# A change to a kernel

A Trainium2 kernel in raw Bass. Each change is traced through the code before it is run; then its result is given, and at the end why.

## The inputs

From the reference program:

~~~python
kernel_name = 'mk_audio_tower_d1_tok_audfeat1024_r4_d98b23'
~~~

The reference program's inputs, by name, type and shape:

~~~text
x: float32 [32, 750, 256]
L0_attn_Wq: float32 [256, 256]
L0_attn_Wk: float32 [256, 256]
L0_attn_Wv: float32 [256, 256]
L0_attn_Wb: float32 [256, 4]
L0_attn_conv_q_w: float32 [256, 4]
L0_attn_conv_k_w: float32 [256, 4]
L0_attn_conv_v_w: float32 [256, 4]
L0_attn_fir_short_w: float32 [4, 64, 3]
L0_attn_fir_long_w: float32 [4, 64, 63]
L0_attn_mlp_w1: float32 [288, 512]
L0_attn_mlp_b1: float32 [512]
L0_attn_mlp_w2: float32 [512, 16]
L0_attn_mlp_b2: float32 [16]
L0_attn_gate_log_temp: float32 [4]
L0_attn_o_norm_w: float32 [64]
L0_attn_Wo: float32 [256, 256]
L0_ffn_proj_w: float32 [6, 256]
L0_ffn_anchors: float32 [6, 6]
L0_ffn_routing_temp: float32 []
L0_ffn_w1: float32 [6, 256, 128]
L0_ffn_w2: float32 [6, 128, 256]
~~~

## The kernel

This version passes the check below. Parts that the changes do not touch are left out, as marked.

~~~python
from contextlib import ExitStack
import concourse.bass as bass
from concourse import mybir
F32 = mybir.dt.float32
ALU = mybir.AluOpType
ACT = mybir.ActivationFunctionType
AX = mybir.AxisListType
P = 128
D = 256
HALF = D // P
SEG, STEP = 256, 2
BLK = 3
T = BLK * P
NH, DH = 4, 64
# ... lines 15 to 32 left out
    def now(self, it, k=None):
        return self.sem, (it + self.primed) * self.per + (self.per if k is None else k)
    def before(self, it, back=1):
# ... lines 36 to 38 left out
def audio_tower(nc, x, w, out):
    NB = x.shape[0]
    NSYS = NB * NM * NQ // P
    with ExitStack() as ctx:
        def sem(name):
            return ctx.enter_context(nc.semaphore(name))
        def banks():
            return [c.enter_context(nc.psum_tensor(f"bank{n}", [P, 512], F32)) for n in range(8)]
# ... lines 47 to 60 left out
        def sb(name, shape):
            return ctx.enter_context(nc.sbuf_tensor(name, shape, F32))
# ... lines 63 to 93 left out
def first_phase(nc, x, w, shared, v_all):
    NB, dram, bank, ident, upper, expanded = (shared[k] for k in ("NB", "dram", "bank", "ident", "upper", "expanded"))
    with ExitStack() as c:
        def sb(name, shape):
            return c.enter_context(nc.sbuf_tensor(name, shape, F32))
# ... lines 99 to 102 left out
        loaded = c.enter_context(nc.semaphore("p1_weights"))
# ... lines 104 to 200 left out
        with nc.Block() as block:
# ... lines 202 to 212 left out
            def _(sp):
                for n, name in enumerate(("Wq", "Wk", "Wv")):
                    sp.dma_start(wqkv[:, :, n * D:(n + 1) * D],
                                 w[name].rearrange("(a p) n -> p a n", a=HALF)).then_inc(loaded, 16)
                    sp.dma_start(convw[:, n * HALF:(n + 1) * HALF, :],
                                 w[f"conv_{name[1]}_w"].rearrange("(a p) k -> p a k", a=HALF)).then_inc(loaded, 16)
                sp.wait_ge(started, 2)
                sp.dma_start(wb[:, :, 2 * NH:], w["Wb"].rearrange("(a p) n -> p a n", a=HALF)).then_inc(loaded, 16)
                sp.dma_start(firw[:, :, :], w["fir_short_w"].rearrange("(a g) v k -> (g v) a k", a=HALF)).then_inc(loaded, 16)
                sp.dma_start(flw[:, :, :], w["fir_long_w"].rearrange("(a g) v k -> (g v) a k", a=HALF)).then_inc(loaded, 16)
                sp.wait_ge(loaded, 16 * 9)
                sp.wait_ge(setup, 5)
                sp.dma_start(dram["taps"].rearrange("(a p) n -> p a n", a=HALF), flr[:, :, :]).then_inc(loaded, 16)
                sp.wait_ge(loaded, 16 * 10)
            @block.gpsimd
            def _(pool):
# ... lines 229 to 231 left out
                pool.wait_ge(loaded, 16 * 9)
# ... lines 233 to 694 left out
def third_phase_weights(nc, ctx):
    def sb(name, shape):
        return ctx.enter_context(nc.sbuf_tensor(name, shape, F32))
# ... lines 698 to 710 left out
    loaded = ctx.enter_context(nc.semaphore("p3_weights"))
    return dict(w1g=w1g, w1s=w1s, b1g=b1g, w2g=w2g, b2g=b2g, wo=wo, onw=onw, router=router, anchors=anchors,
                rclip=rclip, w1e=w1e, w2e=w2e, itemp=itemp, loaded=loaded)
def load_third_phase_weights(nc, sp, w, tail):
    def load(dst, src):
        sp.dma_start(dst, src).then_inc(tail["loaded"], 16)
# ... lines 717 to 733 left out
def second_phase(nc, shared, v_all):
# ... lines 735 to 737 left out
    with ExitStack() as c:
        def sb(name, shape):
            return c.enter_context(nc.sbuf_tensor(name, shape, F32))
# ... lines 741 to 832 left out
def third_phase(nc, w, out, shared, tail):
    NB, dram, bank, ident, upper = (shared[k] for k in ("NB", "dram", "bank", "ident", "upper"))
    with ExitStack() as c:
        def sb(name, shape):
            return c.enter_context(nc.sbuf_tensor(name, shape, F32))
# ... lines 838 to 841 left out
        loaded = tail["loaded"]
# ... lines 843 to 861 left out
        ta = sb("ta", [P, BLK * D])
# ... lines 863 to 925 left out
        fsw_ready, vw_ready = signal("fsw_ready"), signal("vw_ready")
# ... lines 927 to 954 left out
        with nc.Block() as block:
            @block.sync
            def _(sp):
# ... lines 958 to 965 left out
                sp.wait_ge(loaded, 16 * 20)
            @block.scalar
            def _(act):
                act.wait_ge(loaded, 16 * 20)
# ... lines 970 to 997 left out
        with nc.Block() as block:
# ... lines 999 to 1027 left out
            def _(pe):
# ... lines 1029 to 1044 left out
                def merge_a(n):
                    pe.wait_ge(loaded, 1)
# ... lines 1047 to 1053 left out
                def merge_b(n):
                    pe.wait_ge(loaded, 1)
# ... lines 1056 to 1058 left out
                            u22 = UF[f + SC:f + 2 * SC, m, f + SC:f + 2 * SC]
                            mm = pe.matmul(bank[f // DH][f:f + SC, m * SC:(m + 1) * SC],
                                           P1[f + SC:f + 2 * SC, m, :], u22, start=True, stop=True, skip_group_check=True)
                            if f == 0:
                                mm = pe.matmul(bank[0][SC:2 * SC, m * SC:(m + 1) * SC], u22, P1[SC:2 * SC, m, :],
                                               start=True, stop=True, skip_group_check=True)
                    mm.then_inc(u12_ready.sem, 1)
                def merge_c(n):
                    pe.wait_ge(loaded, 1)
                    pe.wait_ge(*u12_copied.now(n))
                    for m in range(NM):
                        mm = pe.matmul(bank[m // 6][DH:P, (m % 6) * DH:(m % 6 + 1) * DH],
                                       ATM[0:DH, m, P + DH:2 * P], TL[0:DH, m, :], start=True, stop=True, skip_group_check=True)
                    mm.then_inc(p1b_ready.sem, 1)
                def merge_d(n):
                    pe.wait_ge(loaded, 1)
                    pe.wait_ge(*p1b_copied.now(n))
                    for m in range(NM):
                        mm = pe.matmul(bank[m // 6][0:DH, (m % 6) * DH:(m % 6 + 1) * DH],
                                       P1B[DH:P, m, :], UF[DH:P, m, DH:P], start=True, stop=True, skip_group_check=True)
                    mm.then_inc(u12b_ready.sem, 1)
                def kb_state(n, s, b):
                    kbT = chans(pa[s], KBT)
                    cols = slice(b * P, (b + 1) * P)
                    pe.wait_ge(*s_copied.now(n, b))
                    pe.wait_ge(*d_ready.now(n, b))
                    for h in range(NH):
                        mm = pe.matmul(bank[h % 2][:, (h // 2) * DH:(h // 2 + 1) * DH],
                                       kbT[head_rows(h), h // 2, cols], S[head_rows(h), h // 2, :], start=True, stop=True)
                    mm.then_inc(r_ready.sem, 1)
                def q_state(n, s, b):
                    qT = chans(pa[s], QT)
                    cols = slice(b * P, (b + 1) * P)
                    pe.wait_ge(*r_copied.now(n, b))
                    for h in range(NH):
                        pe.matmul(bank[h % 2][:, P + (h // 2) * DH:P + (h // 2 + 1) * DH],
                                  qT[head_rows(h), h // 2, cols], S[head_rows(h), h // 2, :],
                                  start=(h < 2), stop=False, skip_group_check=True)
                def updates(n, b, e=None, k=None):
                    if b == 0:
                        pe.wait_ge(*u12b_copied.now(n))
                    if k is not None:
                        pe.wait_ge(*acc_done.now(e, BLK * k))
                    for h in range(NH):
                        mm = pe.matmul(bank[2][:, h * DH:(h + 1) * DH], UF[:, even_heads_first(b, h), :],
                                       R[:, h, :] if b else VB[:, h, :], start=True, stop=True)
                    mm.then_inc(w_ready.sem, 1)
                def state_update(n, s, b, e=None, k=None):
                    ktok = toks(pa[s], KTOK)
                    if k is not None:
                        pe.wait_ge(*he_ready.now(e, k + 1))
                    pe.wait_ge(*w_copied.now(n, b + 1))
                    for h in range(NH):
                        mm = pe.matmul(bank[6][head_rows(h), T + (h // 2) * DH:T + (h // 2 + 1) * DH],
                                       ktok[:, b, h * DH:(h + 1) * DH], W[:, h, :], start=True, stop=True)
                    mm.then_inc(s_ready.sem, 1)
                def outputs(n, b):
                    if b == 0:
                        pe.wait_ge(*u12b_copied.now(n))
                    pe.wait_ge(*w_copied.now(n, b + 1))
                    for h in range(NH):
                        mm = pe.matmul(bank[h % 2][:, P + (h // 2) * DH:P + (h // 2 + 1) * DH],
                                       ATM[:, even_heads_first(b, h), 0:P], W[:, h, :],
# ... lines 1122 to 1127 stand in the diff
                        mm = pe.transpose(bank[3][0:GATE_S, b * P:(b + 1) * P],
                                          SG[:, b, :, :, :].rearrange("p r m h -> p (r m h)"), ident[:, :])
                    mm.then_inc(sgT_ready.sem, 1)
                def gate_x(s, m):
                    for a in range(HALF):
                        pe.matmul(mlp_bank[m][:, 0:T], w1g[:, a, m * P:(m + 1) * P], chans(pb[s], XNT)[:, a, :], start=(a == 0), stop=False)
                def gate_s(m):
                    pe.matmul(mlp_bank[m][:, 0:T], w1s[:, m * P:(m + 1) * P], SGT[:, :], start=False, stop=True)\
                        .then_inc(mlp_ready.sem, 1)
                def gate_out(it):
                    pe.wait_ge(*g1_ready.now(it))
                    for m in range(MC):
                        mm = pe.matmul(bank[5][0:4 * NH, 0:T], w2g[:, m, :], GH[:, m, :], start=(m == 0), stop=(m == MC - 1))
                    mm.then_inc(lT_ready.sem, 1)
                def transpose_logits(it):
                    pe.wait_ge(loaded, 1)
                    pe.wait_ge(*lT_copied.now(it))
                    for b in range(BLK):
                        mm = pe.transpose(bank[4][:, b * 4 * NH:(b + 1) * 4 * NH], LT[:, b * P:(b + 1) * P], ident[0:4 * NH, 0:4 * NH])
                    mm.then_inc(logits_ready.sem, 1)
                def transpose_mixture(it, s):
                    pe.wait_ge(*on_ready.now(it))
                    for a in range(HALF):
                        for b in range(BLK):
                            m = b * NH + a * 2
                            mm = pe.transpose(bank[3 + a][:, b * P:(b + 1) * P],
                                              DL[s][:, m:m + 2, :].rearrange("p m d -> p (m d)"), ident[:, :])
                        mm.then_inc(onT_ready.sem, 1)
                def project_out(it):
                    pe.wait_ge(*onT0_copied.now(it))
                    pe.wait_ge(*onT1_copied.now(it))
                    for b in range(BLK):
                        for a in range(HALF):
                            mm = pe.matmul((bank[5], bank[3])[b // 2][:, (b % 2) * D:(b % 2 + 1) * D], ONT[:, a, b * P:(b + 1) * P],
                                           wo[:, a, :], start=(a == 0), stop=(a == HALF - 1))
                    mm.then_inc(wo_ready.sem, 1)
                def transpose_y(e):
                    pe.wait_ge(*y_ready.now(e))
                    for a in range(HALF):
                        for b in range(BLK):
                            mm = pe.transpose(bank[4 + a][:, b * P:(b + 1) * P],
                                              y[:, b * D + a * P:b * D + (a + 1) * P], ident[:, :])
                        mm.then_inc(yT_ready.sem, 1)
                def route(e):
                    pe.wait_ge(*yT0_copied.now(e))
                    pe.wait_ge(*yT1_copied.now(e))
                    for a in range(HALF):
                        mm = pe.matmul(bank[3][0:ND, 0:T], router[:, a, :], YT[:, a, :], start=(a == 0), stop=(a == HALF - 1))
                    mm.then_inc(z_ready.sem, 1)
                def transpose_q(e):
                    pe.wait_ge(loaded, 1)
                    pe.wait_ge(*acc_done.before(e))
                    pe.wait_ge(*q_ready.now(e))
                    for b in range(BLK):
                        mm = pe.transpose(bank[7][:, b * ND:(b + 1) * ND], qT_[:, b * P:(b + 1) * P], ident[0:ND, 0:ND])
                    mm.then_inc(qtok_ready.sem, 1)
                def hidden(e, k, n=None, b=None):
                    if b is not None:
                        pe.wait_ge(*s_copied.now(n, b + 1))
                    if k:
                        pe.wait_ge(*he_ready.now(e, k))
                    else:
                        pe.wait_ge(*he_ready.before(e))
# ... lines 1191 to 1198 left out
                        pe.wait_ge(*acc_done.now(e, BLK * k))
                    else:
                        pe.wait_ge(*route_step.now(e, 1))
                    for b in range(BLK):
                        mm = pe.matmul(expert_bank(b), HE[k % 2][:, b * P:(b + 1) * P], w2e[:, k, :], start=True, stop=True)
                    mm.then_inc(eo_ready.sem, 1)
                def body(n=None, it=None, e=None, s=0, npair=None, ipair=None):
                    o = 1 - s
                    have_n, have_it, have_e = n is not None, it is not None, e is not None
                    if have_n:
                        pe.wait_ge(*pa_loaded[o].now(npair))
                        products(n, o, 0)
                        products(n, o, 1)
                        products(n, o, 2)
                        products(n, o, 3)
                    if have_e:
                        transpose_y(e)
                    if have_n:
                        products(n, o, 4)
                        pe.wait_ge(*vb_ready.now(n))
                        products(n, o, 5)
                    if have_e:
                        route(e)
                        hidden(e, 0)
                    if have_it:
                        pe.wait_ge(*pb_loaded[s].now(ipair))
                        gate_x(s, 0)
                        gate_x(s, 1)
                        transpose_stats(it)
                    if have_e:
                        transpose_q(e)
                    if have_n:
                        merge_a(n)
                    if have_it:
                        pe.wait_ge(*sgT_copied.now(it))
                        gate_s(0)
                        gate_s(1)
                        gate_x(s, 2)
                        gate_s(2)
                    if have_n:
                        merge_b(n)
                    if have_it:
                        pe.wait_ge(*g1_ready.now(it, 1))
                        gate_x(s, 3)
                        gate_s(3)
                    if have_n:
                        merge_c(n)
                        merge_d(n)
                    if have_it:
                        gate_out(it)
                    for b in range(BLK):
                        k = 2 * b
                        if have_n:
                            if have_e and b:
                                updates(n, b, e, k)
                            else:
                                updates(n, b)
                        if have_it and b == 0:
                            transpose_logits(it)
                        if have_e:
                            hidden(e, k + 1)
                            if have_n:
# ... lines 1261 to 1274 stand in the diff
                            expert_out(e, k + 1)
                        if b < 2 and have_n:
                            kb_state(n, o, b + 1)
                        if b < 2 and have_e:
                            if have_n:
                                hidden(e, k + 2, n, b)
                            else:
                                hidden(e, k + 2)
                        if b < 2 and have_n:
                            q_state(n, o, b + 1)
                body(n=0, s=1, npair=0)
                body(n=1, it=0, s=0, npair=0, ipair=0)
                with pe.Fori(0, NB // 2 - 1) as i:
                    body(2 * i + 2, 2 * i + 1, 2 * i, 1, i + 1, i)
                    body(2 * i + 3, 2 * i + 2, 2 * i + 1, 0, i + 1, i + 1)
                body(it=NB - 1, e=NB - 2, s=1, ipair=NB // 2 - 1)
                body(e=NB - 1, s=0)
            @block.scalar
            def _(act):
                def copy(dst, src):
                    return act.activation(dst, src, ACT.Copy)
                def blocks(n, rows, width):
                    return bank[n][rows, 0:384].rearrange("p (m c) -> p m c", c=width)
                def copy_update(n, b):
                    act.wait_ge(*w_ready.now(n, b + 1))
                    if b == 0:
                        act.wait_ge(*o_ready.before(n))
                    else:
                        act.wait_ge(*o_ready.now(n, b))
                    copy(W[:, :, :].rearrange("p h d -> p (h d)"), bank[2][:, 0:D]).then_inc(w_copied.sem, 1)
                def gelu_gate(it, m):
                    act.wait_ge(*mlp_ready.now(it, m + 1))
                    act.activation(GH[:, m, :], mlp_bank[m][:, 0:T], ACT.Gelu, bias=b1g[:, m:m + 1]).then_inc(g1_ready.sem, 1)
                def gelu_expert(e, k):
                    act.wait_ge(*hid_ready.now(e, k + 1))
                    if k >= 2:
                        act.wait_ge(*eo_ready.now(e, k - 1))
                    else:
                        act.wait_ge(*eo_ready.before(e))
                    act.activation(HE[k % 2][:, :], bank[6][:, 0:T], ACT.Gelu_apprx_tanh).then_inc(he_ready.sem, 1)
                def body(n=None, it=None, e=None, s=0):
                    if e is not None:
                        act.wait_ge(*yT_ready.now(e, 1))
                        act.wait_ge(*hid_ready.before(e))
                        copy(YT[:, 0, :], bank[4][:, 0:T]).then_inc(yT0_copied.sem, 1)
                    if it is not None:
                        act.wait_ge(*vmax_ready.now(it))
                        act.activation(SG[:, :, :, 1, :].rearrange("p b r h -> p r b h"),
                                       st1[:, :, :].rearrange("p r (b h) -> p r b h", b=BLK), ACT.Sqrt).then_inc(std_ready.sem, 1)
                    if e is not None:
                        act.wait_ge(*z_ready.now(e))
                        act.wait_ge(*qtok_ready.before(e))
                        act.activation(qT_[:, :], bank[3][0:ND, 0:T], ACT.Tanh, scale=1.0 / 0.3)\
                            .then_inc(q_ready.sem, 1)
                        act.wait_ge(*lr_ready.now(e))
                        act.activation(ex[:, :, :], rank[:, :, :], ACT.Exp).then_inc(er_ready.sem, 1)
                    if it is not None:
                        act.wait_ge(*sgT_ready.now(it))
                        copy(SGT[:, :], bank[3][0:GATE_S, 0:T]).then_inc(sgT_copied.sem, 1)
                    if n is not None:
                        act.wait_ge(*p1_ready.now(n))
                        copy(P1[SC:2 * SC, :, :], blocks(0, slice(SC, 2 * SC), SC))
                        copy(P1[3 * SC:P, :, :], blocks(1, slice(3 * SC, P), SC)).then_inc(p1_copied.sem, 1)
                    if it is not None:
                        gelu_gate(it, 0)
                        gelu_gate(it, 1)
                        gelu_gate(it, 2)
                    if n is not None:
                        act.wait_ge(*u12_ready.now(n))
                        copy(UF[0:SC, :, SC:2 * SC], blocks(0, slice(0, SC), SC))
                        copy(TL[SC:2 * SC, :, 0:SC], blocks(0, slice(SC, 2 * SC), SC))
                        copy(UF[2 * SC:3 * SC, :, 3 * SC:P], blocks(1, slice(2 * SC, 3 * SC), SC)).then_inc(u12_copied.sem, 1)
                    if it is not None:
                        gelu_gate(it, 3)
                    if n is not None:
                        act.wait_ge(*p1b_ready.now(n))
                        copy(P1B[DH:P, 0:6, :], blocks(0, slice(DH, P), DH))
                        copy(P1B[DH:P, 6:NM, :], blocks(1, slice(DH, P), DH)).then_inc(p1b_copied.sem, 1)
                        act.wait_ge(*u12b_ready.now(n))
                        copy(UF[0:DH, 0:6, DH:P], blocks(0, slice(0, DH), DH))
                        copy(UF[0:DH, 6:NM, DH:P], blocks(1, slice(0, DH), DH)).then_inc(u12b_copied.sem, 1)
                    if it is not None:
                        act.wait_ge(*lT_ready.now(it))
                        act.wait_ge(*logits_ready.before(it))
                        copy(LT[:, :], bank[5][0:4 * NH, 0:T]).then_inc(lT_copied.sem, 1)
                    if e is not None:
                        gelu_expert(e, 0)
                    if n is not None:
                        copy_update(n, 0)
                    if it is not None:
                        act.wait_ge(*lg_ready.now(it))
                        act.activation(WT[:, :, :], L[:, :, :], ACT.Exp).then_inc(wexp_ready.sem, 1)
                    if e is not None:
                        gelu_expert(e, 1)
                        gelu_expert(e, 2)
                    if n is not None:
                        copy_update(n, 1)
                    if e is not None:
                        gelu_expert(e, 3)
                    if it is not None:
                        act.wait_ge(*mix_step.now(it))
                        act.activation(ta[:, :], DL[s][:, :, :].rearrange("p m d -> p (m d)"), ACT.Square).then_inc(sq_ready.sem, 1)
                    if e is not None:
                        gelu_expert(e, 4)
                    if n is not None:
                        copy_update(n, 2)
                    if e is not None:
                        gelu_expert(e, 5)
                    if it is not None:
                        act.wait_ge(*onT_ready.now(it, 1))
                        copy(ONT[:, 0, :], bank[3][:, 0:T]).then_inc(onT0_copied.sem, 1)
                body(n=0, s=1)
                body(n=1, it=0, s=0)
                with act.Fori(0, NB // 2 - 1) as i:
                    body(2 * i + 2, 2 * i + 1, 2 * i, 1)
                    body(2 * i + 3, 2 * i + 2, 2 * i + 1, 0)
                body(it=NB - 1, e=NB - 2, s=1)
                body(e=NB - 1, s=0)
            @block.vector
            def _(dve):
                def mask(n, k):
                    e = (k % 2) * (NM // 2) + (k // 2) * 2
                    dve.wait_ge(*qk_ready.now(n, k + 1))
                    dve.tensor_tensor(ATM[:, e:e + 2, :], bank[k % 2][:, :].rearrange("p (m c) -> p m c", m=2),
                                      upper[:, :].unsqueeze(1).broadcast_to([P, 2, 2 * P]), ALU.mult).then_inc(masked.sem, 1)
                def transpose_diagonals(n):
                    dve.wait_ge(*uf_loaded.now(n))
                    dve.wait_ge(*p1b_copied.before(n))
                    dve.transpose(TL[0:SC, :, 0:SC], UF[0:SC, :, 0:SC])
                    dve.transpose(TL[SC:2 * SC, :, SC:2 * SC], UF[SC:2 * SC, :, SC:2 * SC])
                    dve.transpose(TL[2 * SC:3 * SC, :, 0:SC], UF[2 * SC:3 * SC, :, 2 * SC:3 * SC]).then_inc(tdiag_ready.sem, 1)
                def input_stats(n, s, pair):
                    dve.wait_ge(*pb_loaded[s].now(pair))
                    dve.wait_ge(*fl_loaded[s].now(pair))
                    for m in range(NM):
                        dve.bn_stats(ST[:, 0, m, :], heads(pb[s], FSF)[:, m, :])
                        dve.bn_stats(ST[:, 1, m, :], heads(fl[s], 0)[:, m, :])
                        dve.bn_stats(ST[:, 3, m, :], heads(pa[s], VTOK)[:, m, :])
                def remainder(n, b):
                    dve.wait_ge(*r_ready.now(n, b))
                    for odd in range(2):
                        r = dve.tensor_tensor(R[:, odd::2, :], VB[:, b * NH + odd:(b + 1) * NH:2, :],
                                              bank[odd][:, 0:2 * DH].rearrange("p (m d) -> p m d", m=2), ALU.subtract)
                    r.then_inc(r_copied.sem, 1)
                def state(n, b):
                    dve.wait_ge(*s_ready.now(n, b + 1))
                    new = bank[6][:, T:T + 2 * DH].rearrange("p (m d) -> p m d", m=2)
                    if b == 0:
                        dve.tensor_copy(S[:, :, :], new).then_inc(s_copied.sem, 1)
                    else:
                        dve.tensor_tensor(S[:, :, :], S[:, :, :], new, ALU.add).then_inc(s_copied.sem, 1)
                def delta_out(n, s, b):
                    rq = pa[s][:, RQ:RQ + NM].rearrange("p (b h) -> p b h", b=BLK)
                    dve.wait_ge(*o_ready.now(n, b + 1))
                    for odd in range(2):
                        d = dve.tensor_tensor(DL[s][:, b * NH + odd:(b + 1) * NH:2, :],
                                              bank[odd][:, P:P + 2 * DH].rearrange("p (m d) -> p m d", m=2),
                                              rq[:, b, odd::2].unsqueeze(2).broadcast_to([P, 2, DH]), ALU.mult)
                    d.then_inc(d_ready.sem, 1)
                def branch_statistics(n, s):
                    dve.wait_ge(*d_ready.now(n))
                    for m in range(NM):
                        ins = dve.bn_stats(ST[:, 2, m, :], DL[s][:, m, :])
                    ins.then_inc(branch_stats.sem, 1)
                    dve.wait_ge(*branch_stats.now(n))
                    dve.wait_ge(*sgT_ready.before(n))
                    dve.tensor_tensor(st1[:, :, :], ST[:, :, :, 1], ST[:, :, :, 4], ALU.add)
                    dve.tensor_tensor(st2[:, :, :], ST[:, :, :, 1], ST[:, :, :, 4], ALU.subtract)
                    dve.tensor_tensor(st3[:, :, :], ST[:, :, :, 2], ST[:, :, :, 5], ALU.add).then_inc(stat_step.sem, 1)
# ... lines 1444 to 1481 left out
                def mix_add(it, s, step, other):
                    dve.wait_ge(*mix_step.now(it, step))
                    dve.tensor_tensor(DL[s][:, :, :], DL[s][:, :, :], other, ALU.add).then_inc(mix_step.sem, 1)
                def mean_squares(it):
                    dve.wait_ge(*sq_ready.now(it))
                    dve.tensor_reduce(s12[:, :], ta[:, :].rearrange("p (m d) -> p m d", d=DH), AX.X, ALU.add).then_inc(ss_ready.sem, 1)
                    dve.wait_ge(*ss_ready.now(it))
                    dve.tensor_scalar(m12[:, :], s12[:, :], 1.0 / DH, 1e-5, ALU.mult, ALU.add).then_inc(ms_ready.sem, 1)
# ... lines 1490 to 1514 left out
                        dve.tensor_scalar(y[:, b * D:(b + 1) * D], HA[s][:, b, :], bmv[:, b, 0:1], br[:, b:b + 1],
                                          ALU.subtract, ALU.mult).then_inc(y_ready.sem, 1)
                def routing_logits(e):
                    dve.wait_ge(*qtok_ready.now(e))
                    q = bank[7][:, 0:BLK * ND].rearrange("p (b d) -> p b d", b=BLK)
                    dve.tensor_tensor(cmp[:, :, :, :], q.unsqueeze(2).broadcast_to([P, BLK, NE, ND]),
                                      anchors[:, :, :].unsqueeze(1).broadcast_to([P, BLK, NE, ND]), ALU.mult).then_inc(route_step.sem, 1)
                    dve.wait_ge(*route_step.now(e, 1))
                    dve.tensor_reduce(lg[:, :, :], cmp[:, :, :, :], AX.X, ALU.add).then_inc(route_step.sem, 1)
                    dve.wait_ge(*route_step.now(e, 2))
                    dve.tensor_scalar(we[:, :, :], lg[:, :, :], -float(ND), 0.5, ALU.add, ALU.mult).then_inc(route_step.sem, 1)
                    dve.wait_ge(*route_step.now(e, 3))
                    dve.tensor_scalar(lg[:, :, :], we[:, :, :], rclip[:, 0:1], None, ALU.mult).then_inc(route_step.sem, 1)
                    dve.wait_ge(*route_step.now(e, 4))
                    other = lg[:, :, :].unsqueeze(2).broadcast_to([P, BLK, NE, NE])
                    own = lg[:, :, :].unsqueeze(3).broadcast_to([P, BLK, NE, NE])
                    dve.tensor_tensor(cmp[:, :, :, :], other, own, ALU.is_gt)
                    dve.tensor_tensor(eqs[:, :, :, :], other, own, ALU.is_equal)
                    dve.tensor_reduce(me[:, :], lg[:, :, :], AX.X, ALU.max).then_inc(route_step.sem, 1)
                    dve.wait_ge(*route_step.now(e, 5))
                    dve.tensor_tensor(eqs[:, :, :, :], eqs[:, :, :, :], before_e[:, :, :].unsqueeze(1).broadcast_to([P, BLK, NE, NE]), ALU.mult)\
                        .then_inc(route_step.sem, 1)
                    dve.tensor_tensor(rank[:, :, :], lg[:, :, :], me[:, :].unsqueeze(2).broadcast_to([P, BLK, NE]), ALU.subtract)\
                        .then_inc(lr_ready.sem, 1)
                    dve.wait_ge(*route_step.now(e, 6))
                    dve.tensor_tensor(cmp[:, :, :, :], cmp[:, :, :, :], eqs[:, :, :, :], ALU.add).then_inc(route_step.sem, 1)
                    dve.wait_ge(*route_step.now(e, 7))
                    dve.tensor_reduce(we[:, :, :], cmp[:, :, :, :], AX.X, ALU.add).then_inc(route_step.sem, 1)
                    dve.wait_ge(*route_step.now(e, 8))
                    dve.tensor_scalar(lg[:, :, :], we[:, :, :], 1.5, None, ALU.is_lt).then_inc(route_step.sem, 1)
                def routing_weights(e):
                    dve.wait_ge(*er_ready.now(e))
                    dve.wait_ge(*route_step.now(e, 9))
                    dve.tensor_tensor(ex[:, :, :], ex[:, :, :], lg[:, :, :], ALU.mult).then_inc(we_step.sem, 1)
                    dve.wait_ge(*we_step.now(e, 1))
                    dve.tensor_reduce(se[:, :], ex[:, :, :], AX.X, ALU.add).then_inc(we_step.sem, 1)
                    dve.wait_ge(*we_step.now(e, 2))
                    dve.reciprocal(re[:, :], se[:, :]).then_inc(we_step.sem, 1)
                    dve.wait_ge(*we_step.now(e, 3))
                    dve.tensor_tensor(we[:, :, :], ex[:, :, :], re[:, :].unsqueeze(2).broadcast_to([P, BLK, NE]), ALU.mult)\
                        .then_inc(we_step.sem, 1)
                def add_expert(e, s, k):
                    if k == 0:
                        dve.wait_ge(*we_step.now(e, 4))
                    dve.wait_ge(*eo_ready.now(e, k + 1))
                    for b in range(BLK):
                        if k:
                            dve.wait_ge(*acc_done.now(e, BLK * (k - 1) + b + 1))
                        dve.scalar_tensor_tensor(out=HA[s][:, b, :], in0=expert_bank(b),
                                                 scalar=we[:, b, k:k + 1], in1=HA[s][:, b, :], op0=ALU.mult, op1=ALU.add)\
                            .then_inc(acc_done.sem, 1)
                def body(n=None, it=None, e=None, s=0, npair=None, more=True):
                    o = 1 - s
                    have_n, have_it, have_e = n is not None, it is not None, e is not None
                    if have_n:
                        mask(n, 2)
                    if have_e:
                        dve.wait_ge(*yT_ready.now(e, 2))
                        dve.tensor_copy(YT[:, 1, :], bank[5][:, 0:T]).then_inc(yT1_copied.sem, 1)
                    if have_n:
                        mask(n, 3)
                    if have_it:
                        branch_statistics(it, s)
# ... lines 1578 to 1588 stand in the diff
                    if have_it:
                        gate_logits(it)
                    if have_e:
                        add_expert(e, o, 0)
                    if have_n:
                        state(n, 0)
                        delta_out(n, o, 0)
                    if have_it:
                        gate_weights(it)
                        mix_own(it, s)
                    if have_n:
                        remainder(n, 1)
                    if have_e:
# ... lines 1602 to 1624 stand in the diff
                        normed_mixture(it, s)
                        dve.wait_ge(*onT_ready.now(it, 2))
                        dve.tensor_copy(ONT[:, 1, :], bank[4][:, 0:T]).then_inc(onT1_copied.sem, 1)
                    if have_n:
                        delta_out(n, o, 2)
                    if have_it:
                        residual(it, s)
                    if more:
                        mask(n + 1, 0)
                        mask(n + 1, 1)
                    if have_it:
                        second_norm(it, s)
                    if have_e:
                        add_expert(e, o, 5)
                mask(0, 0)
                mask(0, 1)
                body(n=0, s=1, npair=0)
                body(n=1, it=0, s=0, npair=0)
                with dve.Fori(0, NB // 2 - 2) as i:
                    body(2 * i + 2, 2 * i + 1, 2 * i, 1, i + 1)
                    body(2 * i + 3, 2 * i + 2, 2 * i + 1, 0, i + 1)
                body(NB - 2, NB - 3, NB - 4, 1, NB // 2 - 1)
                body(NB - 1, NB - 2, NB - 3, 0, NB // 2 - 1, more=False)
                body(it=NB - 1, e=NB - 2, s=1, more=False)
                body(e=NB - 1, s=0, more=False)
            @block.gpsimd
            def _(pool):
                def body(n=None, it=None, e=None, s=0, npair=None):
                    o = 1 - s
                    if n is not None:
                        pool.wait_ge(*pa_loaded[o].now(npair))
                        pool.wait_ge(*r_copied.before(n))
                        pool.tensor_tensor(VB[:, :, :], heads(pa[o], VTOK),
                                           pa[o][:, VBS:VBS + NM].unsqueeze(2).broadcast_to([P, NM, DH]), ALU.mult)\
                            .then_inc(vb_ready.sem, 1)
                    if it is not None:
                        pool.wait_ge(*wt_step.now(it))
                        pool.tensor_tensor(ta[:, :].rearrange("p (m d) -> p m d", d=DH), heads(pb[s], FSF),
                                           WT[:, :, 0:1].broadcast_to([P, NM, DH]), ALU.mult).then_inc(fsw_ready.sem, 1)
                        pool.tensor_tensor(tb[:, :].rearrange("p (m d) -> p m d", d=DH), heads(pa[s], VTOK),
                                           WT[:, :, 3:4].broadcast_to([P, NM, DH]), ALU.mult).then_inc(vw_ready.sem, 1)
                        pool.wait_ge(*ms_ready.now(it))
                        pool.tensor_tensor(r12[:, :], m12[:, :], minus_half[:, :], ALU.pow).then_inc(rr_ready.sem, 1)
                        pool.wait_ge(*veps_ready.now(it))
                        pool.tensor_tensor(br[:, :], bv[:, :], minus_half[:, 0:BLK], ALU.pow).then_inc(rstd_ready.sem, 1)
                body(n=0, s=1, npair=0)
                body(n=1, it=0, s=0, npair=0)
                with pool.Fori(0, NB // 2 - 1) as i:
                    body(2 * i + 2, 2 * i + 1, 2 * i, 1, i + 1)
                    body(2 * i + 3, 2 * i + 2, 2 * i + 1, 0, i + 1)
                body(it=NB - 1, e=NB - 2, s=1)
                body(e=NB - 1, s=0)
_ATTN = ["Wq", "Wk", "Wv", "Wb", "conv_q_w", "conv_k_w", "conv_v_w", "fir_short_w", "fir_long_w", "mlp_w1", "mlp_b1",
         "mlp_w2", "mlp_b2", "gate_log_temp", "o_norm_w", "Wo"]
_FFN = ["proj_w", "anchors", "routing_temp", "w1", "w2"]
def kernel(**inputs):
    import numpy as _np
    import concourse.bacc as _bacc
    from concourse import mybir as _mybir
    from concourse.bass_utils import run_bass_kernel_spmd as _run
    nc = _bacc.Bacc("TRN2", target_bir_lowering=False, num_devices=1)
    arrays = {}
    def give(name):
# ... lines 1688 to 1698 left out
~~~

## The check

Each version is built for the chip and then run in the instruction-level simulator with its race detector on. The run must end, and the outputs must be finite and agree with the reference within bounds. A version can fail by a data race, a semaphore race, a deadlock, NaN or inf, wrong values, a read of memory that it has not written, or a refusal by the build. The simulator fills memory that was never written with NaN and refuses most reads of bytes that still belong to an earlier tile. The race detector takes semaphore waits and drains, with what follows from them, as order. Queue order serves between TensorE's matmuls and transposes, except in the row-tile case below; on another engine it does not order a compute instruction's write after an earlier compute instruction's read, whatever the distance. It also counts as data races, when nothing orders them, two engines on one PSUM bank and 32-partition quadrant, reads included; two matmuls from different row tiles of one tiling mode into one bank and quadrant; and two Pool instructions in which different Q7 cores both read or both write the same 16 partitions, the cores being counted from each operand's start partition. A wait on an engine's compute instruction covers its earlier compute instructions. Most reads of SBUF or PSUM bytes last written under another tensor's name are refused, padding included.

## Change 1, to the kernel above

~~~diff
--- before.py
+++ after.py
@@ -1122,6 +1122,7 @@
                                        start=(b == 0 and h < 2), stop=True, skip_group_check=True)
                     mm.then_inc(o_ready.sem, 1)
                 def transpose_stats(it):
+                    pe.wait_ge(loaded, 1)
                     pe.wait_ge(*std_ready.now(it))
                     pe.wait_ge(*q_ready.before(it))
                     for b in range(BLK):
@@ -1261,14 +1262,14 @@
                                 expert_out(e, k, n, b)
                             else:
                                 expert_out(e, k)
-                        if b == 2 and have_it:
-                            transpose_mixture(it, s)
                         if have_n:
                             if b < 2 and have_e:
                                 state_update(n, o, b, e, k + 1)
                             elif b < 2:
                                 state_update(n, o, b)
                             outputs(n, b)
+                        if b == 2 and have_it:
+                            transpose_mixture(it, s)
                         if b == 2 and have_it:
                             project_out(it)
                         if have_e:
@@ -1578,11 +1579,10 @@
                     if have_n:
                         mask(n, 4)
                         mask(n, 5)
-                    if have_e:
-                        routing_logits(e)
                     if have_n:
                         transpose_diagonals(n)
                     if have_e:
+                        routing_logits(e)
                         routing_weights(e)
                     if have_n:
                         input_stats(n, o, npair)
@@ -1602,23 +1602,22 @@
                         add_expert(e, o, 1)
                     if have_it:
                         mix_add(it, s, 2, tc_[:, :, :])
+                        dve.wait_ge(*fsw_ready.now(it))
+                        mix_add(it, s, 3, ta[:, :].rearrange("p (m d) -> p m d", d=DH))
                     if have_e:
                         add_expert(e, o, 2)
                     if have_n:
                         state(n, 1)
-                        delta_out(n, o, 1)
-                    if have_it:
-                        dve.wait_ge(*fsw_ready.now(it))
-                        mix_add(it, s, 3, ta[:, :].rearrange("p (m d) -> p m d", d=DH))
-                    if have_n:
-                        remainder(n, 2)
                     if have_it:
                         dve.wait_ge(*vw_ready.now(it))
                         mix_add(it, s, 4, tb[:, :].rearrange("p (m d) -> p m d", d=DH))
+                    if have_n:
+                        delta_out(n, o, 1)
+                        remainder(n, 2)
+                    if have_it:
+                        mean_squares(it)
                     if have_e:
                         add_expert(e, o, 3)
-                    if have_it:
-                        mean_squares(it)
                     if have_e:
                         add_expert(e, o, 4)
                     if have_it:
~~~

### Trace

1. The hunks.
 - PE `transpose_stats` gains `pe.wait_ge(loaded, 1)`.
 - PE at b=2: `transpose_mixture` (banks 3, 4) goes behind `outputs(n, 2)` (banks 0, 1).
 - DVE: `routing_logits` goes behind `transpose_diagonals` (TL, UF).
 - DVE tail: `mix_add` 3 moves ahead of `add_expert(e,2)`; `mix_add` 4 directly behind `state(n,1)`; `delta_out(n,1)` and `remainder(n,2)` follow; `mean_squares` moves ahead of `add_expert(e,3)`.

2. Added wait. Can different increments meet `loaded >= 1`? `loaded` is `tail["loaded"]`, and the preceding Block holds `sp.wait_ge(loaded, 16 * 20)` and the same on act. The count is 320 before this Block's PE code, and no printed line clears or raises it here. The wait is met at once, each trip.

3. Diagonals first. `transpose_diagonals` waits `uf_loaded.now(n)` and `p1b_copied.before(n)`. TL's former readers and ACT's TL copy precede `p1b_copied` of n-1: `merge_c` reads TL, increments `p1b_ready`, and ACT copies after it. No routing wait is needed for this. The SP lines that feed `uf_loaded` are left out; nothing printed ties them to `routing_logits`.

4. Could this stall PE or ACT? PE issues `transpose_q(e)` before `merge_a(n)`, and ACT gives `q_ready` before its `p1_ready` wait. `routing_logits` therefore gets `qtok_ready`, produces `lr_ready`, ACT gives `er_ready`, and `routing_weights` proceeds. No edge runs backward.

5. Do neighbours lose a wait? `routing_weights` follows `routing_logits` directly, but has `route_step.now(e, 9)` for `lg` and `er_ready` for `ex`. Writing `we` in `routing_logits` after reads by `add_expert(e-1,5)` is covered through `qtok_ready`, since `transpose_q` has `acc_done.before(e)`. Both survive the move.

6. Mixture steps. `mix_add` 2, 3, 4 wait for counts 2, 3, 4 within the item and raise to 3, 4, 5, still in that order. `fsw_ready` and `vw_ready` waits moved with their adds. Pool needs only `wt_step.now(it)`, raised by earlier DVE work. ACT's Square overwrites `ta` after `mix_step.now(it)`, hence after add 3 read it.

7. Middle trip with n, it, e: does early `mean_squares` close a cycle? It needs `sq_ready`. ACT reaches Square after `copy_update(n,1)` and `gelu_expert(e,3)`, then needs count 5, which DVE has already issued. Gelu 3 needs `hid_ready` 4 and `eo_ready` 2, from PE `hidden(e,3)` and `expert_out(e,1)`; PE at b=1 first needs `acc_done` 6, from experts 0 and 1. Neither needs `add_expert(e,3)`. The cycle does not exist.

8. `state(n,1)` needs `s_ready` 2; `state_update(...,3)` waits `he_ready` 4 (gelu 3) and `w_copied` 2, both before Square on ACT. Then `delta_out(n,1)` uses `outputs(n,1)`. `remainder(n,2)` needs `kb_state(n,2)`, behind `expert_out(e,3)`, whose `acc_done` count 9 is experts 0 to 2, already issued on DVE. `kb_state` waits `d_ready` 2, so banks 0 and 1 are not rewritten under the delayed `delta_out`.

9. PE at b=2: `updates(n,2,e,4)` waits `acc_done` 12, i.e. expert 3, now behind `mean_squares`. Square precedes `copy_update(n,2)` on ACT, so the chain Square, `mean_squares`, expert 3, `updates`, `copy_update(n,2)` runs forward. Gelu 4 in between needs `hidden(e,4)`, issued at b=1, and `eo_ready` 3.

10. Then `outputs(n,2)` waits `w_copied` 3 and is met without `transpose_mixture`. `on_ready` needs DVE past expert 4, whose `expert_out(e,4)` is ahead of `outputs`. ACT's `onT_ready` wait follows gelu 5, whose `hidden(e,5)` is also earlier. DVE awaits `onT_ready` 2 before `delta_out(n,2)`; PE does not wait for that.

11. Banks: outputs accumulate in 0 and 1 after `q_state`, which waited `r_copied`; transposes of `DL[s]` go to 3 and 4, while `delta_out` writes `DL[o]`. The Trainium skill makes two engines on one bank and quadrant an error; ACT reading bank 3 after `onT_ready` 1 meets PE in bank 4 only. `project_out` still waits for both copies. `state(n,1)` reads bank 6 after gelu 3 has finished, and `hidden(e,4)` waits for `s_copied`. `expert_bank` is left out, but its PE order and waits are unchanged here.

12. Ends: body(n=1, it=0) drops expert waits; Square precedes `copy_update(n,2)`, and `mean_squares` follows `remainder(n,2)`, which needs only `copy_update(n,1)`. The body with it=NB-1, e=NB-2 drops n; the step 7 chain holds. The first and last single-item bodies have no mixture.

13. No fault is found. The riskiest new access is `mean_squares` ahead of expert 3, closed by `act.wait_ge(*mix_step.now(it))` standing before `gelu_expert(e, 4)`. The forecast is a pass, with left-out bank maps and SP lines as residual risk.

Verdict before the run: it passes the check (chance of passing: 87 in 100).

### Result

The version passed the check.

## Why change 1 passed

A near version deadlocked:

~~~text
DeadlockException: Deadlock detected!
simulate(): machine quiescent with 9 timeline(s) still parked — deadlock:
  Core 0: PE waits for ACT, ACT waits for DVE, DVE waits for PE.
  The program has branches, so an instruction said to be still to come may never run.
  Core 0: PE is stuck at I-4028 (EventSemaphore, just before kernel.py:1112): he_ready (Sem246) is 9 and must be >= 10. ACT I-4786 (Activation, kernel.py:1315) adds 1 on each pass of its loop, and ACT is stuck in that loop at I-4816; 23 more instructions would add to it.
[cut]
~~~

From that version to this one:

~~~diff
--- before.py
+++ after.py
@@ -1371,9 +1371,10 @@
                     if n is not None:
                         copy_update(n, 1)
+                    if e is not None:
+                        gelu_expert(e, 3)
                     if it is not None:
                         act.wait_ge(*mix_step.now(it))
                         act.activation(ta[:, :], DL[s][:, :, :].rearrange("p m d -> p (m d)"), ACT.Square).then_inc(sq_ready.sem, 1)
                     if e is not None:
-                        gelu_expert(e, 3)
                         gelu_expert(e, 4)
                     if n is not None:
~~~

The place that could most easily break is the loop body with n, it and e. On DVE, `state(n, 1)` stands before the `mix_add` of step 4. It needs the second `s_ready` increment of the item. PE gives that in `state_update(n, o, b, e, k + 1)` at b=1, behind `pe.wait_ge(*he_ready.now(e, k + 1))`, that is, four expert activations. ACT's Square in turn waits for `mix_step.now(it)`, which needs that `mix_add`, behind `state(n, 1)`.

The line that keeps this open is `gelu_expert(e, 3)` ahead of `act.wait_ge(*mix_step.now(it))`. It needs only `hid_ready` 4 and `eo_ready` 2, both obtainable before `state(n, 1)`.

The near version had Square first. Its message reports `he_ready (Sem246) is 9 and must be >= 10`; with six increments per item, 10 is 6 + 4, so `gelu_expert(e, 3)` is the missing one. PE waits for ACT, ACT (likely at Square) for DVE, and DVE (likely in `state(n, 1)`) for PE. The code's in-order waits decide the case. The kernel before change 1 also had `state(n, 1)` ahead of the last two `mix_add` calls, and the same ACT order protected it.

On a chip. No chip run of this version is shown, and a pass in the simulator leaves that open.

The trace in hindsight. Steps 7 and 8 decided it: `state_update(...,3)` waits for `he_ready` 4, and gelu 3 precedes Square on ACT. Recounted, `acc_done` 6, 9 and 12 and `eo_ready` 2 and 3 agree with the code. The final weighing names Square before `gelu_expert(e, 4)` as the closing line; the near run shows that the tighter edge is `gelu_expert(e, 3)` before Square, which step 8 had stated. Steps 3 and 11 rested on left-out lines for the `uf_loaded` feed and the `expert_bank` map, and steps 6 and 7 took a `mix_step` count of 5 whose declaration is left out. The pass settles those doubts for the simulator only.

To carry over. When an in-order engine's work moves behind a wait on another engine, follow that wait through every engine back to the first, and check that each increment it needs is issued ahead of the blocking wait on its own queue.
